# A change to a kernel

A Trainium2 kernel in raw Bass. Each change is traced through the code before it is run; then its result is given, and at the end why.

## The inputs

From the reference program:

~~~python
kernel_name = 'mk_flamingo_gated_d1_seqx_r8_6fd95e'
~~~

The reference program's inputs, by name, type and shape:

~~~text
x: float32 [32, 56, 256]
ctx_1024: float32 [32, 1500, 128]
mask_BxS2_bf1: bool [32, 1500]
g_xattn: float32 [1]
g_ffn: float32 [1]
L0_xattn_Wq: float32 [256, 2048]
L0_xattn_Wk: float32 [128, 1024]
L0_xattn_Wv: float32 [128, 1024]
L0_xattn_Wo: float32 [2048, 256]
L0_ffn_gate_w: float32 [8, 256]
L0_ffn_router_bias: float32 [8]
L0_ffn_W1: float32 [8, 256, 176]
L0_ffn_W3: float32 [8, 256, 176]
L0_ffn_W2: float32 [8, 176, 256]
L0_ffn_sw1: float32 [352, 256]
L0_ffn_sw3: float32 [352, 256]
L0_ffn_sw2: float32 [256, 352]
~~~

## The kernel

This version passes the check below. Parts that the changes do not touch are left out, as marked.

~~~python
from contextlib import ExitStack
import concourse.bass as bass
from concourse import mybir
F32, F16, BF16, U8 = mybir.dt.float32, mybir.dt.float16, mybir.dt.bfloat16, mybir.dt.uint8
ACT = mybir.ActivationFunctionType
ALU = mybir.AluOpType
AX = mybir.AxisListType
B, T, D = 32, 56, 256
S, DV = 1500, 128
H, KV, DH = 16, 8, 128
E, TOPK, INTER, NSH = 8, 2, 176, 352
NC = 12
SP = S // NC
Q = H * T
NQ = Q // 128
HALF = Q // 2
NSEG, SEG = 3, S // 3
GB = 8
G = B // GB
GT = GB * T
NT, TT = 4, GT // 4
KD = D // 128
HID = E * INTER + NSH
NH = -(-HID // 128)
HLAST = HID - (NH - 1) * 128
VC = DV + 1
EPS = 1e-5
MASKED = -1e30
WS = 64.0
NS = 256.0
LOW = 32
NPB = 4
LAG = 3
SEG_SLOTS = [(3,), (0, 2, 3), (1,), (0,), (0,), (0, 2, 3), (0, 2, 3), (0, 2, 3), (0, 2, 3), (0, 2), (), ()]
OUT_SLOTS, MAX_SLOT, ROW_SLOTS = ((3, 2), (4, 2)), (10, 0), ((10, 3), (11, 0))
N_SEG = NQ * NSEG
N_M, N_O = N_SEG + 1 + len(ROW_SLOTS), len(OUT_SLOTS)
def turn_plan(has_next, has_last):
    plan, n = [[[] for _ in range(4)] for _ in range(NC)], 0
    for k in range(NC):
        for slot in SEG_SLOTS[k] if has_next else ():
            plan[k][slot].append(("seg", n))
            n += 1
    assert n == (N_SEG if has_next else 0)
    if has_next:
        plan[MAX_SLOT[0]][MAX_SLOT[1]].append(("max", 0))
        for j, (k, slot) in enumerate(ROW_SLOTS):
            plan[k][slot].append(("row", j))
    if has_last:
        for j, (k, slot) in enumerate(OUT_SLOTS):
            plan[k][slot].append(("out", j))
    return plan
def build(nc, x, ctx, ctxT, mask, maskT, g_xattn, g_ffn, wqT, wkT, wvT, wo, gateT, rbias, w1, w3, w2, ident, blocks,
          expand, before, low, out):
    with ExitStack() as stack:
        def sb(name, shape, dt):
            return stack.enter_context(nc.sbuf_tensor(name, shape, dt))
        def ps(name, shape, dt):
            return stack.enter_context(nc.psum_tensor(name, shape, dt))
        def sem(name):
            return stack.enter_context(nc.semaphore(name))
        sc_ps = [ps(f"sc_ps{i}", [128, 2, 512], F32) for i in range(2)]
        o_ps = ps("o_ps", [128, 3, 512], F32)
        a_ps = ps("a_ps", [128, 512], F32)
        m_hl = [sb(f"m_{p}", [128, KD, H, 128], F16) for p in ("hi", "lo")]
        n_hl = [sb(f"n_{p}", [128, H, D], F16) for p in ("hi", "lo")]
        w1_hl = [sb(f"w1_{p}", [128, KD, NH * 128], F16) for p in ("hi", "lo")]
        w3_hl = [sb(f"w3_{p}", [128, KD, NH * 128], F16) for p in ("hi", "lo")]
        w2_hl = [sb(f"w2_{p}", [128, NH, D], F16) for p in ("hi", "lo")]
        gate_sb = sb("gate_sb", [128, KD, E], F32)
        bias_sb = sb("bias_sb", [128, E], F32)
        id_sb = sb("id_sb", [128, 128], F32)
# ... lines 73 to 75 left out
        gates_in = sb("gates_in", [128, 2], F32)
        gates_th = sb("gates_th", [128, 2], F32)
        gates = sb("gates", [128, 2], F32)
        nothing = sb("nothing", [128, 4], F32)
        low_rows = sb("low_rows", [64, 1], F32)
        q_all = sb("q_all", [128, GB, 2, Q], F16)
        q_st = sb("q_st", [128, 2, 2, Q], F16)
# ... lines 83 to 87 left out
        cv = [keys[:, u, 2 * S:].rearrange("p (c n) -> p c n", c=NC) for u in range(2)]
        mask_n = sb("mask_n", [128, NC], U8)
        mask_b = sb("mask_b", [128, S], BF16)
        mask_c = sb("mask_c", [128, 2, NC], F32)
        spread_w = sb("spread_w", [128, 128], BF16)
        shift_m = sb("shift_m", [128, Q], BF16)
        shift_b = sb("shift_b", [128, 2, Q], F32)
        p_f = sb("p_f", [128, 2, Q], F32)
        p_hl = sb("p_hl", [128, NPB, 2, Q], F16)
        h_hl = p_hl
        s_f = p_f[:, 0, :].rearrange("p (u n) -> p u n", u=2)
        v_f = p_f[:, 1, :].rearrange("p (u n) -> p u n", u=2)
        max_junk = sb("max_junk", [128, SEG], BF16)
        maxes = sb("maxes", [128, NQ, NSEG], F32)
        neg_max = sb("neg_max", [128, NQ], F32)
        neg_pad = sb("neg_pad", [128, 128], F32)
        max_hi = sb("max_hi", [64, 128], BF16)
        max_rest = sb("max_rest", [64, 128], F32)
        den = sb("den", [128, NQ], F32)
        rden = sb("rden", [128, NQ], F32)
        o_f = sb("o_f", [128, NQ, DV], F32)
        xg = sb("xg", [128, NT, D], F32)
        xn = sb("xn", [128, NT, D], F32)
        xt_f = o_f[:, :, :].rearrange("p j d -> p (j d)").rearrange("p (k n) -> p k n", k=KD)
        xt_hl = [sb(f"xt_{p}", [128, KD, GT], F16) for p in ("hi", "lo")]
        proj_t = xt_f
        stats = sb("stats", [128, NT, 6], F32)
# ... lines 115 to 118 left out
        r_exp = sb("r_exp", [128, NT, E], F32)
# ... lines 120 to 127 left out
        g_pad = sb("g_pad", [128, NT, 128], F32)
        g_hi = sb("g_hi", [64, GT], F16)
        g_t = sb("g_t", [128, GT], F16)
# ... lines 131 to 147 left out
        mask_ready = sem("mask_ready")
# ... lines 149 to 157 left out
        a_full = sem("a_full")
        a_used = sem("a_used")
        neg_ready = sem("neg_ready")
        shift_ready = sem("shift_ready")
        o_ready = sem("o_ready")
        ot_hi = sem("ot_hi")
        dve_m = sem("dve_m")
        dve_o = sem("dve_o")
# ... lines 166 to 185 left out
        g_ready = sem("g_ready")
# ... lines 187 to 203 left out
        N_CONSTS = 9
        N_ZERO = 8
        N_MIX = 2 * H
# ... lines 207 to 210 left out
        def mix_ps(n):
            b = banks[n % 4][:, 0:2 * 128]
            return b.rearrange("p (k n) -> p k n", k=KD) if n < H else b
        def turns_before(g, i):
            return g * ((N_M + N_O) * GB) + (i * (N_M + N_O) + (N_M if isinstance(i, int) and i == 0 else N_M - N_O))
        STEPS_M = 2
        SPLIT_CT_AT, SPLIT_C_AT = 0, 4
        def m_of(b):
            return b * STEPS_M
        def body_loop(eng, per_batch):
            def run(g):
                half = g * (GB // 2)
                per_batch(g, 0, 0, half, True, False)
                with eng.Fori(0, (GB - 2) // 2) as r:
                    per_batch(g, r * 2 + 1, 1, half + r, False, False)
                    per_batch(g, r * 2 + 2, 0, half + r + 1, False, False)
                per_batch(g, GB - 1, 1, half + (GB // 2 - 1), False, True)
            return run
# ... lines 229 to 251 left out
            def batch(g, i, u, v, first, last):
                b = g * GB + i
                sp.wait_ge(split_done, b * 2 + 1)
                sp.dma_start(ct_f[:, :], ctxT[bass.ds(b, 1)].rearrange("b d s -> (b d) s")).then_inc(ctx_in, 16)
                sp.dma_start(mask_u8[:, :], maskT[bass.ds(b, 1), :].rearrange("b s -> (b s)").partition_broadcast(128)
                             ).then_inc(ctx_in, 16)
                sp.dma_start(mask_n[0:SP, :], mask[bass.ds(b, 1), :].rearrange("b (p c) -> (b p) c", c=NC)
                             ).then_inc(ctx_in, 16)
                sp.dma_start(c_f[0:SP, :, :], ctx[bass.ds(b, 1)].rearrange("b (p c) d -> (b p) c d", c=NC)
                             ).then_inc(ctx_in, 16)
                sp.wait_ge(q_ready, g * H + H)
                if not first:
                    sp.wait_ge(scored, b * NC - NC + 1)
                sp.dma_start(q_st[:, u, :, :], q_all[:, bass.ds(i, 1), :, :].rearrange("p b u q -> p (b u) q")
                             ).then_inc(staged[u], 16)
# ... lines 267 to 286 left out
            def split_ct(b, u):
                pool.wait_ge(ct_hi_ready, b + 1)
                nc.gpsimd.tensor_tensor(ct[u][1], ct_f[:, :], ct[u][0], ALU.subtract).then_inc(split_done, 1)
            def split_c(b, u):
                pool.wait_ge(c_hi_ready, b + 1)
                nc.gpsimd.tensor_tensor(cv[u][0:SP, :, VC:], c_f[0:SP, :, :], cv[u][0:SP, :, 0:DV], ALU.subtract
                                        ).then_inc(split_done, 1)
            def batch(g, i, u, v, first, last):
                b = g * GB + i
                for k in range(NC):
                    pool.wait_ge(p_f_ready, b * NC + k + 1)
                    nc.gpsimd.tensor_tensor(p_hl[0:SP, k % NPB, 1, :], p_f[0:SP, k % 2, :], p_hl[0:SP, k % NPB, 0, :],
                                            ALU.subtract).then_inc(p_ready, 1)
                    if not last and k == SPLIT_CT_AT:
                        split_ct(b + 1, 1 - u)
                    if not last and k == SPLIT_C_AT + 1:
                        split_c(b + 1, 1 - u)
# ... lines 304 to 309 left out
        def _(act):
# ... lines 311 to 323 left out
            def layer_norm(n):
                act.wait_ge(ln_step, n * 3 + 3)
                nc.scalar.activation(sd[0:TT, :], var_eps[0:TT, :], ACT.Sqrt).then_inc(ln_sd, 1)
                for k in range(KD):
                    act.wait_ge(xt_full, n * KD + k + 1)
                    nc.scalar.activation(xt_f[:, k, :], o_ps[:, k, 0:GT], ACT.Copy)
                    nc.scalar.activation(xt_hl[0][:, k, :], o_ps[:, k, 0:GT], ACT.Copy).then_inc(xt_hi_ready, 1)
            def split_ct(b, u, first):
                act.wait_ge(ctx_in, b * 64 + 64)
                if not first:
                    act.wait_ge(scored, b * NC - NC + 1)
                nc.scalar.activation(ct[u][0], ct_f[:, :], ACT.Copy).then_inc(ct_hi_ready, 1)
            def split_c(b, u, first):
                if not first:
                    act.wait_ge(summed, b * NC - NC)
                nc.scalar.activation(cv[u][0:SP, :, 0:DV], c_f[0:SP, :, :], ACT.Copy).then_inc(c_hi_ready, 1)
            def masks(b, u):
                act.wait_ge(neg_ready, b + 1)
                nc.scalar.activation(mask_b[:, :], mask_u8[:, :], ACT.Copy, scale=-MASKED, bias=MASKED
                                     )
                nc.scalar.activation(mask_c[0:SP, u, :], mask_n[0:SP, :], ACT.Copy, scale=-MASKED, bias=MASKED
                                     ).then_inc(mask_ready, 1)
            def row_turn(b, u, j, turn):
                act.wait_ge(a_full, turn)
                nc.scalar.activation(shift_b[:, u, j * HALF:(j + 1) * HALF], a_ps[:, 0:HALF], ACT.Copy
                                     ).then_inc(a_used, 1)
            def out_turn(b, j, i_last):
                lo, hi = (0, 512) if j == 0 else (512, Q)
                act.wait_ge(a_full, i_last)
                nc.scalar.activation(q_all[:, bass.ds(b[1], 1), 0, lo:hi].rearrange("p b q -> p (b q)"),
                                     a_ps[:, 0:hi - lo], ACT.Copy).then_inc(ot_hi, 1)
            def batch(g, i, u, v, first, last):
                b = g * GB + i
                plan = turn_plan(not last, not first)
                turn, base = [0], turns_before(g, i)
                def fill(k, slots):
                    for kind, j in sum([plan[k][slot] for slot in slots], []):
                        turn[0] += 1
                        if kind == "out":
                            out_turn((b, i - 1), j, base + turn[0])
                        if kind == "row":
                            row_turn(b + 1, 1 - u, j, base + turn[0])
                for k in range(NC):
                    n = b * NC + k
                    fill(k, (0, 1))
                    if k == SPLIT_CT_AT and not last:
                        split_ct(b + 1, 1 - u, first)
                    act.wait_ge(shifted, n + 1)
                    if not (first and k < NPB):
                        act.wait_ge(summed, n - NPB + 1)
                    scores = sc_ps[k % 2][0:SP, :, 0:HALF]
                    nc.scalar.activation(p_hl[0:SP, k % NPB, 0, :].rearrange("p (a n) -> p a n", a=2), scores,
                                         ACT.Exp).then_inc(p_hi_ready, 1)
                    if not (first and k < 2):
                        act.wait_ge(p_ready, n - 1)
                    nc.scalar.activation(p_f[0:SP, k % 2, :].rearrange("p (a n) -> p a n", a=2), scores,
                                         ACT.Exp).then_inc(p_f_ready, 1)
                    fill(k, (2, 3))
                    if k == SPLIT_CT_AT and not last:
                        masks(b + 1, 1 - u)
                    if k == SPLIT_C_AT and not last:
                        split_c(b + 1, 1 - u, first)
            run = body_loop(act, batch)
            with act.Fori(0, G) as g:
# ... lines 388 to 397 left out
                split_ct(b0, 0, True)
                masks(b0, 0)
                split_c(b0, 0, True)
                for j in range(2):
                    row_turn(b0, 0, j, g * ((N_M + N_O) * GB) + N_SEG + 2 + j)
                run(g)
                for j in range(N_O):
                    out_turn((b0 + GB - 1, GB - 1), j, g * ((N_M + N_O) * GB) + (N_M + N_O) * GB - N_O + j + 1)
                for k in range(KD):
                    act.wait_ge(proj_full, g * KD + k + 1)
                    nc.scalar.activation(proj_t[:, k, :], banks[k][:, 0:GT], ACT.Copy).then_inc(proj_copied, 1)
                layer_norm(g * 2 + 1)
                act.wait_ge(logits_full, g + 1)
                nc.scalar.activation(r_exp[0:TT, :, :].rearrange("p t e -> p (t e)"), a_ps[0:TT, 0:NT * E], ACT.Exp,
                                     scale=-1.0).then_inc(r_exp_ready, 1)
                for j in range(NH):
                    act.wait_ge(h_full, g * NH + j + 1)
# ... lines 415 to 423 left out
        def _(dve):
            dve.sem_inc(neg_ready, 1)
            nc.vector.memset(shift_m[:, :], 0.0).then_inc(zeroed_dve, 1)
            nc.vector.memset(neg_pad[:, :], 0.0).then_inc(zeroed_dve, 1)
            nc.vector.memset(nothing[:, 1:3], 0.0)
            nc.vector.memset(g_pad[:, :, :], 0.0).then_inc(zeroed_dve, 1)
            dve.wait_ge(zeroed_dve, 3)
            nc.vector.memset(g_pad[:, :, E:E + 1], 1.0).then_inc(zeroed_dve, 1)
# ... lines 432 to 447 left out
            dve.wait_ge(gates_ready, 2)
            dve.wait_ge(zeroed_dve, 4)
            dve.wait_ge(consts_in, 16 * N_CONSTS)
            def carry_wait():
                nc.vector.tensor_copy(nothing[:, 1:2], nothing[:, 2:3])
            def layer_norm(n):
                for t in range(NT):
                    s = nc.vector.bn_stats(stats[0:TT, t, :], xg[0:TT, t, :])
                s.then_inc(ln_step, 1)
                dve.wait_ge(ln_step, n * 3 + 1)
                carry_wait()
                for t in range(NT):
                    s = nc.vector.bn_aggr(mv[0:TT, t, :], stats[0:TT, t, :])
                s.then_inc(ln_step, 1)
                dve.wait_ge(ln_step, n * 3 + 2)
                nc.vector.tensor_scalar(var_eps[0:TT, :], mv[0:TT, :, 1], EPS, None, ALU.add).then_inc(ln_step, 1)
                dve.wait_ge(ln_sd, n + 1)
                nc.vector.reciprocal(rstd[0:TT, :], sd[0:TT, :]).then_inc(ln_rstd, 1)
                dve.wait_ge(ln_rstd, n + 1)
                for t in range(NT):
                    nc.vector.tensor_scalar(xn[0:TT, t, :], xg[0:TT, t, :], mv[0:TT, t, 0:1], rstd[0:TT, t:t + 1],
                                            ALU.subtract, ALU.mult).then_inc(xn_ready, 1)
                for k in range(KD):
                    dve.wait_ge(xt_hi_ready, n * KD + k + 1)
                    nc.vector.tensor_tensor(xt_hl[1][:, k, :], o_ps[:, k, 0:GT], xt_hl[0][:, k, :], ALU.subtract
                                            ).then_inc(xt_ready, 1)
            def seg(b, u, n, turn):
                dve.wait_ge(a_full, turn)
                if n == 0:
                    dve.wait_ge(mask_ready, b + 1)
                carry_wait()
                j, s = n // NSEG, n % NSEG
                nc.vector.tensor_tensor_reduce(max_junk[:, :], a_ps[:, 0:SEG], mask_b[:, s * SEG:(s + 1) * SEG],
                                               1.0, -3e38, ALU.add, ALU.max, maxes[:, j, s:s + 1]
                                               ).then_inc(a_used, 1)
                return j, s
            def negate(b, turn):
                dve.wait_ge(a_used, turn)
                nc.vector.tensor_reduce(neg_max[:, :], maxes[:, :, :], AX.X, ALU.max, negate=True).then_inc(dve_m, 1)
                dve.wait_ge(dve_m, m_of(b) + 1)
                for at in (0, LOW):
                    s = nc.vector.tensor_scalar(neg_pad[:, at:at + NQ], neg_max[:, :], 1e28, None, ALU.min)
                s.then_inc(neg_ready, 1)
            def shift(b, turn):
                dve.wait_ge(a_full, turn)
                nc.vector.tensor_copy(max_hi[:, :], a_ps[0:64, 0:128]).then_inc(dve_m, 1)
                dve.wait_ge(dve_m, m_of(b) + 2)
                nc.vector.scalar_tensor_tensor(max_rest[:, :], max_hi[:, :], low_rows[:, 0:1], a_ps[0:64, 0:128],
                                               ALU.mult, ALU.add).then_inc(a_used, 1)
                dve.wait_ge(a_used, turn)
                nc.vector.tensor_tensor(shift_m[0:64, :].rearrange("p (j n) -> p j n", j=NQ), blocks_sb[:, :, :],
                                        max_rest[:, :].unsqueeze(1).broadcast_to([64, NQ, 128]), ALU.mult
                                        ).then_inc(shift_ready, 1)
            def normalise(b):
                dve.wait_ge(summed, b * NC + NC)
                six = o_ps[:, 0:2, 0:3 * VC].rearrange("p a (j n) -> p a j n", j=3)
                one = o_ps[:, 2, 0:VC]
                nc.vector.tensor_scalar(den[:, 0:6].rearrange("p (a j) -> p a j", a=2), six[:, :, :, DV], 1e-30, None,
                                        ALU.max)
                nc.vector.tensor_scalar(den[:, 6:7], one[:, DV:VC], 1e-30, None, ALU.max).then_inc(dve_o, 1)
                dve.wait_ge(dve_o, b * 2 + 1)
                nc.vector.reciprocal(rden[:, :], den[:, :]).then_inc(dve_o, 1)
                dve.wait_ge(dve_o, b * 2 + 2)
                for a in range(2):
                    nc.vector.tensor_tensor(o_f[:, 3 * a:3 * a + 3, :], six[:, a, :, 0:DV],
                                            rden[:, 3 * a:3 * a + 3].unsqueeze(2).broadcast_to([128, 3, DV]), ALU.mult)
                nc.vector.tensor_scalar(o_f[:, 6, :], one[:, 0:DV], rden[:, 6:7], None, ALU.mult).then_inc(o_ready, 1)
            def out_turn(b, i, j):
                lo, hi = (0, 512) if j == 0 else (512, Q)
                dve.wait_ge(ot_hi, b * N_O + j + 1)
                nc.vector.tensor_tensor(q_all[:, bass.ds(i, 1), 1, lo:hi].rearrange("p b q -> p (b q)"),
                                        a_ps[:, 0:hi - lo],
                                        q_all[:, bass.ds(i, 1), 0, lo:hi].rearrange("p b q -> p (b q)"),
                                        ALU.subtract).then_inc(a_used, 1)
            def add_shift(b, k, u, turns):
                dve.wait_ge(scored, b * NC + k + 2)
                if k == 0:
                    dve.wait_ge(a_used, turns)
                halves = sc_ps[k % 2][0:SP, :, 0:HALF]
                nc.vector.scalar_tensor_tensor(halves, halves, mask_c[0:SP, u, k:k + 1],
                                               shift_b[0:SP, u, :].rearrange("p (a n) -> p a n", a=2),
                                               ALU.add, ALU.add).then_inc(shifted, 1)
            def take(kind, j, g, i, u, turn):
                b = g * GB + i
                if kind == "seg":
                    seg(b + 1, 1 - u, j, turn)
                    if j == N_SEG - 1:
                        negate(b + 1, turn)
                elif kind == "max":
                    shift(b + 1, turn)
                elif kind == "out":
                    out_turn(b - 1, i - 1, j)
            def batch(g, i, u, v, first, last):
                b = g * GB + i
                plan = turn_plan(not last, not first)
                turn, base = 0, turns_before(g, i)
                for k in range(NC):
                    for slot in range(4):
                        if slot == 1:
                            if k == LAG - 1 and not first:
                                normalise(b - 1)
                            add_shift(b, k, u, base)
                        for kind, j in plan[k][slot]:
                            turn += 1
                            take(kind, j, g, i, u, base + turn)
            run = body_loop(dve, batch)
            with dve.Fori(0, G) as g:
                dve.wait_ge(x_in, g * 16 + 16)
# ... lines 556 to 561 left out
                                                   q_all[:, :, 0, at], ALU.mult, ALU.subtract).then_inc(q_ready, 1)
                b0 = g * GB
                turn0 = g * ((N_M + N_O) * GB)
                for n in range(N_SEG):
                    seg(b0, 0, n, turn0 + n + 1)
                negate(b0, turn0 + N_SEG)
                shift(b0, turn0 + N_SEG + 1)
                run(g)
                normalise(b0 + GB - 1)
                for j in range(N_O):
                    out_turn(b0 + GB - 1, GB - 1, j)
                for t in range(NT):
                    if t == 0:
                        dve.wait_ge(proj_back, g * KD + KD)
# ... lines 576 to 610 left out
                                                w_rec[0:TT, :].unsqueeze(2).broadcast_to([TT, NT, E]), ALU.mult)
                s.then_inc(gate_ready, 1)
                dve.wait_ge(g_full, g + 1)
                nc.vector.tensor_copy(g_hi[:, :], a_ps[0:64, 0:GT]).then_inc(g_ready, 1)
                dve.wait_ge(g_ready, g * 2 + 1)
                nc.vector.scalar_tensor_tensor(g_t[0:64, :], g_hi[:, :], low_rows[:, 0:1], a_ps[0:64, 0:GT],
                                               ALU.mult, ALU.add).then_inc(g_ready, 1)
                for j in range(NH):
                    n = g * NH + j
# ... lines 620 to 631 left out
                                            ALU.subtract).then_inc(h_ready, 1)
                dve.wait_ge(h_used, g * NH + NH)
                for t in range(NT):
                    acc = (o_ps[0:TT, 2, :] if t < 2 else a_ps[0:TT, :])[:, (t % 2) * D:(t % 2 + 1) * D]
                    nc.vector.scalar_tensor_tensor(xg[0:TT, t, :], acc, gates[0:TT, 1:2], xg[0:TT, t, :],
                                                   ALU.mult, ALU.add).then_inc(y_ready, 1)
        @block.tensor
        def _(pe):
            def product(outs, lhs, rhs, first=True, last=True, **kw):
                mm = None
                for n, (a, c) in enumerate(((0, 0), (0, 1), (1, 0))):
                    mm = nc.tensor.matmul(outs, lhs[a], rhs[c], start=first and n == 0, stop=last and n == 2, **kw)
                return mm
# ... lines 645 to 662 left out
            def layer_norm(n):
                pe.wait_ge(xn_ready, n * NT + NT)
                for k in range(KD):
                    for t in range(NT):
                        mm = nc.tensor.transpose(o_ps[:, k, t * TT:(t + 1) * TT], xn[0:TT, t, k * 128:(k + 1) * 128],
                                                 id_sb[0:TT, 0:TT])
                    mm.then_inc(xt_full, 1)
                pe.wait_ge(xt_ready, n * KD + KD)
            def take(kind, j, g, i, u, v, turn, turn_free=True):
                b = g * GB + i
                if turn_free:
                    pe.wait_ge(a_used, turn - 1)
                if kind == "seg":
                    if j == 0:
                        pe.wait_ge(ct_hi_ready, b + 2)
                        pe.wait_ge(staged[1 - u], (v + u + 1) * 16)
                    t, s = j // NSEG, j % NSEG
                    mm = nc.tensor.matmul(a_ps[:, 0:SEG], q_st[:, 1 - u, 0, t * 128:(t + 1) * 128],
                                          ct[1 - u][0][:, s * SEG:(s + 1) * SEG], start=True, stop=True)
                elif kind == "row":
                    if j == 0:
                        pe.wait_ge(shift_ready, b + 2)
                    mm = nc.tensor.matmul(a_ps[:, 0:HALF], spread_w[:, :], shift_m[:, j * HALF:(j + 1) * HALF],
                                          start=True, stop=True)
                elif kind == "max":
                    pe.wait_ge(neg_ready, b + 3)
                    mm = nc.tensor.transpose(a_ps[:, 0:128], neg_pad[:, :], id_sb[:, :])
                else:
                    if j == 0:
                        pe.wait_ge(o_ready, b)
                    for t in (range(0, 4) if j == 0 else range(4, NQ)):
                        mm = nc.tensor.transpose(a_ps[:, (t % 4) * 128:(t % 4 + 1) * 128], o_f[:, t, :], id_sb[:, :])
                mm.then_inc(a_full, 1)
            def scores(b, k, u, v, first, slot0):
                n = b * NC + k
                if not (first and k < 2):
                    pe.wait_ge(p_f_ready, n - 1)
                if k == 0:
                    pe.wait_ge(split_done, b * 2 + 2)
                keys_k = slice(k * SP, (k + 1) * SP)
                for n_pass, (kp, qp) in enumerate(((0, 0), (0, 1), (1, 0))):
                    for a in range(2):
                        mm = nc.tensor.matmul(sc_ps[k % 2][0:SP, a, 0:HALF], ct[u][kp][:, keys_k],
                                              q_st[:, u, qp, a * HALF:(a + 1) * HALF], start=n_pass == 0, stop=n_pass == 2)
                    if n_pass == 0:
                        slot0()
                mm.then_inc(scored, 1)
            def weighted(b, k, u, first, slot2):
                pe.wait_ge(p_ready, b * NC + k + 1)
                if k == 0:
                    pe.wait_ge(split_done, b * 2 + 3)
                    if not first:
                        pe.wait_ge(o_ready, b)
                hi, lo = p_hl[0:SP, k % NPB, 0, :], p_hl[0:SP, k % NPB, 1, :]
                for t in range(NQ):
                    q = slice(t * 128, (t + 1) * 128)
                    to = o_ps[:, t // 3, (t % 3) * VC:(t % 3 + 1) * VC]
                    for n, (p, c, w) in enumerate(((hi, 0, VC), (hi, VC, DV), (lo, 0, VC))):
                        mm = nc.tensor.matmul(to[:, 0:w], p[:, q], cv[u][0:SP, k, c:c + w],
                                              start=k == 0 and t % 3 == 0 and n == 0, stop=k == NC - 1 and n == 2,
                                              skip_group_check=True)
                    if t == 3:
                        slot2()
                mm.then_inc(summed, 1)
            def batch(g, i, u, v, first, last):
                b = g * GB + i
                plan = turn_plan(not last, not first)
                base = turns_before(g, i)
                before = [0]
                def fill(k, slot):
                    for kind, j in plan[k][slot]:
                        before[0] += 1
                        take(kind, j, g, i, u, v, base + before[0])
                for k in range(NC):
                    if k == LAG - 1 and not first:
                        weighted(b - 1, NC - 1, 1 - u, False, lambda: None)
                    scores(b, k, u, v, first, lambda: fill(k, 0))
                    fill(k, 1)
                    if k >= LAG:
                        weighted(b, k - LAG, u, first, lambda: fill(k, 2))
                    elif k < LAG - 1 and not first:
                        weighted(b - 1, NC - LAG + k, 1 - u, False, lambda: fill(k, 2))
                    else:
                        fill(k, 2)
                    fill(k, 3)
            run = body_loop(pe, batch)
            with pe.Fori(0, G) as g:
# ... lines 750 to 757 left out
                b0 = g * GB
                turn0 = g * ((N_M + N_O) * GB)
                pe.wait_ge(q_ready, g * H + H)
                for n, (kind, j) in enumerate([("seg", j) for j in range(N_SEG)] + [("max", 0), ("row", 0), ("row", 1)]):
                    take(kind, j, g, -1, 1, g * (GB // 2) - 1, turn0 + n + 1, n > 0)
                run(g)
                for k in range(NC - LAG, NC):
                    weighted(b0 + GB - 1, k, 1, False, lambda: None)
                for j in range(N_O):
                    take("out", j, g, GB, 0, 0, turn0 + (N_M + N_O) * GB - N_O + j + 1)
                pe.wait_ge(a_used, turn0 + (N_M + N_O) * GB)
                for k in range(KD):
                    for h in range(H):
# ... lines 771 to 780 left out
                layer_norm(g * 2 + 1)
                for t in range(NT):
                    for k in range(KD):
                        mm = nc.tensor.matmul(a_ps[0:TT, t * E:(t + 1) * E], xt_f[:, k, t * TT:(t + 1) * TT],
                                              gate_sb[:, k, :], start=k == 0, stop=k == KD - 1)
                mm.then_inc(logits_full, 1)
                pe.wait_ge(gate_ready, g + 1)
                for t in range(NT):
                    mm = nc.tensor.transpose(a_ps[:, t * TT:(t + 1) * TT], g_pad[0:TT, t, :], id_sb[0:TT, 0:TT])
                mm.then_inc(g_full, 1)
                pe.wait_ge(g_ready, g * 2 + 2)
                def down(j):
                    pe.wait_ge(h_ready, g * NH + j + 1)
                    for t in range(NT):
                        acc = (o_ps[0:TT, 2, :] if t < 2 else a_ps[0:TT, :])[:, (t % 2) * D:(t % 2 + 1) * D]
                        hid = [h_hl[:, j % 2, p, t * TT:(t + 1) * TT] for p in range(2)]
                        mm = product(acc, hid, [w[:, j, :] for w in w2_hl], j == 0 and t % 2 == 0, j == NH - 1,
                                     skip_group_check=True)
                    mm.then_inc(h_used, 1)
# ... lines 800 to 813 left out
def kernel(x, ctx_1024, mask_BxS2_bf1, g_xattn, g_ffn, L0_xattn_Wq, L0_xattn_Wk, L0_xattn_Wv, L0_xattn_Wo,
# ... lines 815 to 819 left out
    def lay(a):
        return np.ascontiguousarray(a)
# ... lines 822 to 832 left out
    before = np.zeros((128, E * E), np.float32)
# ... lines 834 to 857 left out
    aps = {n: nc.dram_tensor(f"in_{n}", a.shape, mb.dt.from_np(a.dtype), kind="ExternalInput").ap()
           for n, a in arrays.items()}
    out = nc.dram_tensor("out", (B * T, D), F32, kind="ExternalOutput").ap()
# ... lines 861 to 864 left out
~~~

## The check

Each version is built for the chip and then run in the instruction-level simulator with its race detector on. The run must end, and the outputs must be finite and agree with the reference within bounds. A version can fail by a data race, a semaphore race, a deadlock, NaN or inf, wrong values, a read of memory that it has not written, or a refusal by the build. The simulator fills memory that was never written with NaN and refuses most reads of bytes that still belong to an earlier tile. The race detector takes semaphore waits and drains, with what follows from them, as order. Queue order serves between TensorE's matmuls and transposes, except in the row-tile case below; on another engine it does not order a compute instruction's write after an earlier compute instruction's read, whatever the distance. It also counts as data races, when nothing orders them, two engines on one PSUM bank and 32-partition quadrant, reads included; two matmuls from different row tiles of one tiling mode into one bank and quadrant; and two Pool instructions in which different Q7 cores both read or both write the same 16 partitions, the cores being counted from each operand's start partition. A wait on an engine's compute instruction covers its earlier compute instructions. Most reads of SBUF or PSUM bytes last written under another tensor's name are refused, padding included.

## Change 1, to the kernel above

~~~diff
--- before.py
+++ after.py
@@ -24,6 +24,7 @@
 NH = -(-HID // 128)
 HLAST = HID - (NH - 1) * 128
 VC = DV + 1
+CUT = 512 - 3 * VC
 EPS = 1e-5
 MASKED = -1e30
 WS = 64.0
@@ -31,10 +32,11 @@
 LOW = 32
 NPB = 4
 LAG = 3
-SEG_SLOTS = [(3,), (0, 2, 3), (1,), (0,), (0,), (0, 2, 3), (0, 2, 3), (0, 2, 3), (0, 2, 3), (0, 2), (), ()]
-OUT_SLOTS, MAX_SLOT, ROW_SLOTS = ((3, 2), (4, 2)), (10, 0), ((10, 3), (11, 0))
+SEG_SLOTS = [(3,), (0, 2, 3), (), (0, 3), (0, 3), (0, 2, 3), (0, 2), (0, 2), (0, 2, 3), (0, 2), (0,), ()]
+OUT_SLOTS, MAX_SLOT, ROW_SLOTS = ((3, 2), (4, 2)), (10, 3), ((11, 2), (11, 3))
 N_SEG = NQ * NSEG
 N_M, N_O = N_SEG + 1 + len(ROW_SLOTS), len(OUT_SLOTS)
+PROLOGUE = [("seg", j) for j in range(N_SEG)] + [("max", 0), ("row", 0), ("row", 1)]
 def turn_plan(has_next, has_last):
     plan, n = [[[] for _ in range(4)] for _ in range(NC)], 0
     for k in range(NC):
@@ -60,8 +62,8 @@
         def sem(name):
             return stack.enter_context(nc.semaphore(name))
         sc_ps = [ps(f"sc_ps{i}", [128, 2, 512], F32) for i in range(2)]
-        o_ps = ps("o_ps", [128, 3, 512], F32)
-        a_ps = ps("a_ps", [128, 512], F32)
+        o_ps = ps("o_ps", [128, 2, 512], F32)
+        a_ps = ps("a_ps", [128, 2, 512], F32)
         m_hl = [sb(f"m_{p}", [128, KD, H, 128], F16) for p in ("hi", "lo")]
         n_hl = [sb(f"n_{p}", [128, H, D], F16) for p in ("hi", "lo")]
         w1_hl = [sb(f"w1_{p}", [128, KD, NH * 128], F16) for p in ("hi", "lo")]
@@ -76,7 +78,7 @@
         gates_in = sb("gates_in", [128, 2], F32)
         gates_th = sb("gates_th", [128, 2], F32)
         gates = sb("gates", [128, 2], F32)
-        nothing = sb("nothing", [128, 4], F32)
+        nothing = sb("nothing", [128, 5], F32)
         low_rows = sb("low_rows", [64, 1], F32)
         q_all = sb("q_all", [128, GB, 2, Q], F16)
         q_st = sb("q_st", [128, 2, 2, Q], F16)
@@ -97,7 +99,6 @@
         h_hl = p_hl
         s_f = p_f[:, 0, :].rearrange("p (u n) -> p u n", u=2)
         v_f = p_f[:, 1, :].rearrange("p (u n) -> p u n", u=2)
-        max_junk = sb("max_junk", [128, SEG], BF16)
         maxes = sb("maxes", [128, NQ, NSEG], F32)
         neg_max = sb("neg_max", [128, NQ], F32)
         neg_pad = sb("neg_pad", [128, 128], F32)
@@ -108,6 +109,7 @@
         o_f = sb("o_f", [128, NQ, DV], F32)
         xg = sb("xg", [128, NT, D], F32)
         xn = sb("xn", [128, NT, D], F32)
+        max_junk = [xn[:, 2 * a:2 * a + 2, :].rearrange("p t d -> p (t d)")[:, 0:SEG] for a in range(2)]
         xt_f = o_f[:, :, :].rearrange("p j d -> p (j d)").rearrange("p (k n) -> p k n", k=KD)
         xt_hl = [sb(f"xt_{p}", [128, KD, GT], F16) for p in ("hi", "lo")]
         proj_t = xt_f
@@ -343,15 +345,11 @@
                                      )
                 nc.scalar.activation(mask_c[0:SP, u, :], mask_n[0:SP, :], ACT.Copy, scale=-MASKED, bias=MASKED
                                      ).then_inc(mask_ready, 1)
-            def row_turn(b, u, j, turn):
+            def out_turn(b, j, turn, a):
+                lo, hi = (0, 512) if j == 0 else (512, Q)
                 act.wait_ge(a_full, turn)
-                nc.scalar.activation(shift_b[:, u, j * HALF:(j + 1) * HALF], a_ps[:, 0:HALF], ACT.Copy
-                                     ).then_inc(a_used, 1)
-            def out_turn(b, j, i_last):
-                lo, hi = (0, 512) if j == 0 else (512, Q)
-                act.wait_ge(a_full, i_last)
                 nc.scalar.activation(q_all[:, bass.ds(b[1], 1), 0, lo:hi].rearrange("p b q -> p (b q)"),
-                                     a_ps[:, 0:hi - lo], ACT.Copy).then_inc(ot_hi, 1)
+                                     a_ps[:, a, 0:hi - lo], ACT.Copy).then_inc(ot_hi, 1)
             def batch(g, i, u, v, first, last):
                 b = g * GB + i
                 plan = turn_plan(not last, not first)
@@ -360,9 +358,7 @@
                     for kind, j in sum([plan[k][slot] for slot in slots], []):
                         turn[0] += 1
                         if kind == "out":
-                            out_turn((b, i - 1), j, base + turn[0])
-                        if kind == "row":
-                            row_turn(b + 1, 1 - u, j, base + turn[0])
+                            out_turn((b, i - 1), j, base + turn[0], (turn[0] - 1) % 2)
                 for k in range(NC):
                     n = b * NC + k
                     fill(k, (0, 1))
@@ -398,17 +394,15 @@
                 split_ct(b0, 0, True)
                 masks(b0, 0)
                 split_c(b0, 0, True)
-                for j in range(2):
-                    row_turn(b0, 0, j, g * ((N_M + N_O) * GB) + N_SEG + 2 + j)
                 run(g)
                 for j in range(N_O):
-                    out_turn((b0 + GB - 1, GB - 1), j, g * ((N_M + N_O) * GB) + (N_M + N_O) * GB - N_O + j + 1)
+                    out_turn((b0 + GB - 1, GB - 1), j, g * ((N_M + N_O) * GB) + (N_M + N_O) * GB - N_O + j + 1, j)
                 for k in range(KD):
                     act.wait_ge(proj_full, g * KD + k + 1)
                     nc.scalar.activation(proj_t[:, k, :], banks[k][:, 0:GT], ACT.Copy).then_inc(proj_copied, 1)
                 layer_norm(g * 2 + 1)
                 act.wait_ge(logits_full, g + 1)
-                nc.scalar.activation(r_exp[0:TT, :, :].rearrange("p t e -> p (t e)"), a_ps[0:TT, 0:NT * E], ACT.Exp,
+                nc.scalar.activation(r_exp[0:TT, :, :].rearrange("p t e -> p (t e)"), a_ps[0:TT, 0, 0:NT * E], ACT.Exp,
                                      scale=-1.0).then_inc(r_exp_ready, 1)
                 for j in range(NH):
                     act.wait_ge(h_full, g * NH + j + 1)
@@ -425,7 +419,7 @@
             dve.sem_inc(neg_ready, 1)
             nc.vector.memset(shift_m[:, :], 0.0).then_inc(zeroed_dve, 1)
             nc.vector.memset(neg_pad[:, :], 0.0).then_inc(zeroed_dve, 1)
-            nc.vector.memset(nothing[:, 1:3], 0.0)
+            nc.vector.memset(nothing[:, 4:5], 0.0)
             nc.vector.memset(g_pad[:, :, :], 0.0).then_inc(zeroed_dve, 1)
             dve.wait_ge(zeroed_dve, 3)
             nc.vector.memset(g_pad[:, :, E:E + 1], 1.0).then_inc(zeroed_dve, 1)
@@ -448,14 +442,14 @@
             dve.wait_ge(gates_ready, 2)
             dve.wait_ge(zeroed_dve, 4)
             dve.wait_ge(consts_in, 16 * N_CONSTS)
-            def carry_wait():
-                nc.vector.tensor_copy(nothing[:, 1:2], nothing[:, 2:3])
+            def carry_wait(column):
+                nc.vector.tensor_copy(nothing[:, column:column + 1], nothing[:, 4:5])
             def layer_norm(n):
                 for t in range(NT):
                     s = nc.vector.bn_stats(stats[0:TT, t, :], xg[0:TT, t, :])
                 s.then_inc(ln_step, 1)
                 dve.wait_ge(ln_step, n * 3 + 1)
-                carry_wait()
+                carry_wait(3)
                 for t in range(NT):
                     s = nc.vector.bn_aggr(mv[0:TT, t, :], stats[0:TT, t, :])
                 s.then_inc(ln_step, 1)
@@ -471,13 +465,14 @@
                     dve.wait_ge(xt_hi_ready, n * KD + k + 1)
                     nc.vector.tensor_tensor(xt_hl[1][:, k, :], o_ps[:, k, 0:GT], xt_hl[0][:, k, :], ALU.subtract
                                             ).then_inc(xt_ready, 1)
-            def seg(b, u, n, turn):
-                dve.wait_ge(a_full, turn)
+            def seg(b, n, turn, a):
                 if n == 0:
                     dve.wait_ge(mask_ready, b + 1)
-                carry_wait()
+                    carry_wait(2)
+                dve.wait_ge(a_full, turn)
+                carry_wait(a)
                 j, s = n // NSEG, n % NSEG
-                nc.vector.tensor_tensor_reduce(max_junk[:, :], a_ps[:, 0:SEG], mask_b[:, s * SEG:(s + 1) * SEG],
+                nc.vector.tensor_tensor_reduce(max_junk[a], a_ps[:, a, 0:SEG], mask_b[:, s * SEG:(s + 1) * SEG],
                                                1.0, -3e38, ALU.add, ALU.max, maxes[:, j, s:s + 1]
                                                ).then_inc(a_used, 1)
                 return j, s
@@ -488,11 +483,14 @@
                 for at in (0, LOW):
                     s = nc.vector.tensor_scalar(neg_pad[:, at:at + NQ], neg_max[:, :], 1e28, None, ALU.min)
                 s.then_inc(neg_ready, 1)
-            def shift(b, turn):
+            def row(b, u, j, turn, a):
                 dve.wait_ge(a_full, turn)
-                nc.vector.tensor_copy(max_hi[:, :], a_ps[0:64, 0:128]).then_inc(dve_m, 1)
+                nc.vector.tensor_copy(shift_b[:, u, j * HALF:(j + 1) * HALF], a_ps[:, a, 0:HALF]).then_inc(a_used, 1)
+            def shift(b, turn, a):
+                dve.wait_ge(a_full, turn)
+                nc.vector.tensor_copy(max_hi[:, :], a_ps[0:64, a, 0:128]).then_inc(dve_m, 1)
                 dve.wait_ge(dve_m, m_of(b) + 2)
-                nc.vector.scalar_tensor_tensor(max_rest[:, :], max_hi[:, :], low_rows[:, 0:1], a_ps[0:64, 0:128],
+                nc.vector.scalar_tensor_tensor(max_rest[:, :], max_hi[:, :], low_rows[:, 0:1], a_ps[0:64, a, 0:128],
                                                ALU.mult, ALU.add).then_inc(a_used, 1)
                 dve.wait_ge(a_used, turn)
                 nc.vector.tensor_tensor(shift_m[0:64, :].rearrange("p (j n) -> p j n", j=NQ), blocks_sb[:, :, :],
@@ -501,22 +499,24 @@
             def normalise(b):
                 dve.wait_ge(summed, b * NC + NC)
                 six = o_ps[:, 0:2, 0:3 * VC].rearrange("p a (j n) -> p a j n", j=3)
-                one = o_ps[:, 2, 0:VC]
+                one = [o_ps[:, 0, 3 * VC:], o_ps[:, 1, 3 * VC:3 * VC + VC - CUT]]
                 nc.vector.tensor_scalar(den[:, 0:6].rearrange("p (a j) -> p a j", a=2), six[:, :, :, DV], 1e-30, None,
                                         ALU.max)
-                nc.vector.tensor_scalar(den[:, 6:7], one[:, DV:VC], 1e-30, None, ALU.max).then_inc(dve_o, 1)
+                nc.vector.tensor_scalar(den[:, 6:7], one[1][:, DV - CUT:VC - CUT], 1e-30, None, ALU.max).then_inc(dve_o, 1)
                 dve.wait_ge(dve_o, b * 2 + 1)
                 nc.vector.reciprocal(rden[:, :], den[:, :]).then_inc(dve_o, 1)
                 dve.wait_ge(dve_o, b * 2 + 2)
                 for a in range(2):
                     nc.vector.tensor_tensor(o_f[:, 3 * a:3 * a + 3, :], six[:, a, :, 0:DV],
                                             rden[:, 3 * a:3 * a + 3].unsqueeze(2).broadcast_to([128, 3, DV]), ALU.mult)
-                nc.vector.tensor_scalar(o_f[:, 6, :], one[:, 0:DV], rden[:, 6:7], None, ALU.mult).then_inc(o_ready, 1)
-            def out_turn(b, i, j):
+                nc.vector.tensor_scalar(o_f[:, 6, 0:CUT], one[0], rden[:, 6:7], None, ALU.mult)
+                nc.vector.tensor_scalar(o_f[:, 6, CUT:DV], one[1][:, 0:DV - CUT], rden[:, 6:7], None, ALU.mult
+                                        ).then_inc(o_ready, 1)
+            def out_turn(b, i, j, a):
                 lo, hi = (0, 512) if j == 0 else (512, Q)
                 dve.wait_ge(ot_hi, b * N_O + j + 1)
                 nc.vector.tensor_tensor(q_all[:, bass.ds(i, 1), 1, lo:hi].rearrange("p b q -> p (b q)"),
-                                        a_ps[:, 0:hi - lo],
+                                        a_ps[:, a, 0:hi - lo],
                                         q_all[:, bass.ds(i, 1), 0, lo:hi].rearrange("p b q -> p (b q)"),
                                         ALU.subtract).then_inc(a_used, 1)
             def add_shift(b, k, u, turns):
@@ -527,16 +527,18 @@
                 nc.vector.scalar_tensor_tensor(halves, halves, mask_c[0:SP, u, k:k + 1],
                                                shift_b[0:SP, u, :].rearrange("p (a n) -> p a n", a=2),
                                                ALU.add, ALU.add).then_inc(shifted, 1)
-            def take(kind, j, g, i, u, turn):
-                b = g * GB + i
+            def take(kind, j, g, i, u, base, n):
+                b, turn, a = g * GB + i, base + n, (n - 1) % 2
                 if kind == "seg":
-                    seg(b + 1, 1 - u, j, turn)
+                    seg(b + 1, j, turn, a)
                     if j == N_SEG - 1:
                         negate(b + 1, turn)
                 elif kind == "max":
-                    shift(b + 1, turn)
+                    shift(b + 1, turn, a)
+                elif kind == "row":
+                    row(b + 1, 1 - u, j, turn, a)
                 elif kind == "out":
-                    out_turn(b - 1, i - 1, j)
+                    out_turn(b - 1, i - 1, j, a)
             def batch(g, i, u, v, first, last):
                 b = g * GB + i
                 plan = turn_plan(not last, not first)
@@ -549,7 +551,7 @@
                             add_shift(b, k, u, base)
                         for kind, j in plan[k][slot]:
                             turn += 1
-                            take(kind, j, g, i, u, base + turn)
+                            take(kind, j, g, i, u, base, turn)
             run = body_loop(dve, batch)
             with dve.Fori(0, G) as g:
                 dve.wait_ge(x_in, g * 16 + 16)
@@ -562,14 +564,12 @@
                                                    q_all[:, :, 0, at], ALU.mult, ALU.subtract).then_inc(q_ready, 1)
                 b0 = g * GB
                 turn0 = g * ((N_M + N_O) * GB)
-                for n in range(N_SEG):
-                    seg(b0, 0, n, turn0 + n + 1)
-                negate(b0, turn0 + N_SEG)
-                shift(b0, turn0 + N_SEG + 1)
+                for n, (kind, j) in enumerate(PROLOGUE):
+                    take(kind, j, g, -1, 1, turn0, n + 1)
                 run(g)
                 normalise(b0 + GB - 1)
                 for j in range(N_O):
-                    out_turn(b0 + GB - 1, GB - 1, j)
+                    out_turn(b0 + GB - 1, GB - 1, j, j)
                 for t in range(NT):
                     if t == 0:
                         dve.wait_ge(proj_back, g * KD + KD)
@@ -611,9 +611,9 @@
                                                 w_rec[0:TT, :].unsqueeze(2).broadcast_to([TT, NT, E]), ALU.mult)
                 s.then_inc(gate_ready, 1)
                 dve.wait_ge(g_full, g + 1)
-                nc.vector.tensor_copy(g_hi[:, :], a_ps[0:64, 0:GT]).then_inc(g_ready, 1)
+                nc.vector.tensor_copy(g_hi[:, :], a_ps[0:64, 0, 0:GT]).then_inc(g_ready, 1)
                 dve.wait_ge(g_ready, g * 2 + 1)
-                nc.vector.scalar_tensor_tensor(g_t[0:64, :], g_hi[:, :], low_rows[:, 0:1], a_ps[0:64, 0:GT],
+                nc.vector.scalar_tensor_tensor(g_t[0:64, :], g_hi[:, :], low_rows[:, 0:1], a_ps[0:64, 0, 0:GT],
                                                ALU.mult, ALU.add).then_inc(g_ready, 1)
                 for j in range(NH):
                     n = g * NH + j
@@ -632,7 +632,7 @@
                                             ALU.subtract).then_inc(h_ready, 1)
                 dve.wait_ge(h_used, g * NH + NH)
                 for t in range(NT):
-                    acc = (o_ps[0:TT, 2, :] if t < 2 else a_ps[0:TT, :])[:, (t % 2) * D:(t % 2 + 1) * D]
+                    acc = a_ps[0:TT, t // 2, (t % 2) * D:(t % 2 + 1) * D]
                     nc.vector.scalar_tensor_tensor(xg[0:TT, t, :], acc, gates[0:TT, 1:2], xg[0:TT, t, :],
                                                    ALU.mult, ALU.add).then_inc(y_ready, 1)
         @block.tensor
@@ -668,30 +668,30 @@
                                                  id_sb[0:TT, 0:TT])
                     mm.then_inc(xt_full, 1)
                 pe.wait_ge(xt_ready, n * KD + KD)
-            def take(kind, j, g, i, u, v, turn, turn_free=True):
-                b = g * GB + i
-                if turn_free:
-                    pe.wait_ge(a_used, turn - 1)
+            def take(kind, j, g, i, u, v, base, n, banks_free=False):
+                b, a = g * GB + i, (n - 1) % 2
+                if not banks_free:
+                    pe.wait_ge(a_used, base + (n - 2))
                 if kind == "seg":
                     if j == 0:
                         pe.wait_ge(ct_hi_ready, b + 2)
                         pe.wait_ge(staged[1 - u], (v + u + 1) * 16)
                     t, s = j // NSEG, j % NSEG
-                    mm = nc.tensor.matmul(a_ps[:, 0:SEG], q_st[:, 1 - u, 0, t * 128:(t + 1) * 128],
+                    mm = nc.tensor.matmul(a_ps[:, a, 0:SEG], q_st[:, 1 - u, 0, t * 128:(t + 1) * 128],
                                           ct[1 - u][0][:, s * SEG:(s + 1) * SEG], start=True, stop=True)
                 elif kind == "row":
                     if j == 0:
                         pe.wait_ge(shift_ready, b + 2)
-                    mm = nc.tensor.matmul(a_ps[:, 0:HALF], spread_w[:, :], shift_m[:, j * HALF:(j + 1) * HALF],
+                    mm = nc.tensor.matmul(a_ps[:, a, 0:HALF], spread_w[:, :], shift_m[:, j * HALF:(j + 1) * HALF],
                                           start=True, stop=True)
                 elif kind == "max":
                     pe.wait_ge(neg_ready, b + 3)
-                    mm = nc.tensor.transpose(a_ps[:, 0:128], neg_pad[:, :], id_sb[:, :])
+                    mm = nc.tensor.transpose(a_ps[:, a, 0:128], neg_pad[:, :], id_sb[:, :])
                 else:
                     if j == 0:
                         pe.wait_ge(o_ready, b)
                     for t in (range(0, 4) if j == 0 else range(4, NQ)):
-                        mm = nc.tensor.transpose(a_ps[:, (t % 4) * 128:(t % 4 + 1) * 128], o_f[:, t, :], id_sb[:, :])
+                        mm = nc.tensor.transpose(a_ps[:, a, (t % 4) * 128:(t % 4 + 1) * 128], o_f[:, t, :], id_sb[:, :])
                 mm.then_inc(a_full, 1)
             def scores(b, k, u, v, first, slot0):
                 n = b * NC + k
@@ -716,11 +716,14 @@
                 hi, lo = p_hl[0:SP, k % NPB, 0, :], p_hl[0:SP, k % NPB, 1, :]
                 for t in range(NQ):
                     q = slice(t * 128, (t + 1) * 128)
-                    to = o_ps[:, t // 3, (t % 3) * VC:(t % 3 + 1) * VC]
+                    pieces = [(t // 3, (t % 3) * VC, 0, VC)] if t < 6 else [(0, 3 * VC, 0, CUT), (1, 3 * VC, CUT, VC)]
                     for n, (p, c, w) in enumerate(((hi, 0, VC), (hi, VC, DV), (lo, 0, VC))):
-                        mm = nc.tensor.matmul(to[:, 0:w], p[:, q], cv[u][0:SP, k, c:c + w],
-                                              start=k == 0 and t % 3 == 0 and n == 0, stop=k == NC - 1 and n == 2,
-                                              skip_group_check=True)
+                        for bank, at, c0, c1 in pieces:
+                            c1 = min(c1, w)
+                            mm = nc.tensor.matmul(o_ps[:, bank, at:at + c1 - c0], p[:, q],
+                                                  cv[u][0:SP, k, c + c0:c + c1],
+                                                  start=k == 0 and t in (0, 3) and n == 0,
+                                                  stop=k == NC - 1 and n == 2, skip_group_check=True)
                     if t == 3:
                         slot2()
                 mm.then_inc(summed, 1)
@@ -732,7 +735,7 @@
                 def fill(k, slot):
                     for kind, j in plan[k][slot]:
                         before[0] += 1
-                        take(kind, j, g, i, u, v, base + before[0])
+                        take(kind, j, g, i, u, v, base, before[0])
                 for k in range(NC):
                     if k == LAG - 1 and not first:
                         weighted(b - 1, NC - 1, 1 - u, False, lambda: None)
@@ -758,13 +761,13 @@
                 b0 = g * GB
                 turn0 = g * ((N_M + N_O) * GB)
                 pe.wait_ge(q_ready, g * H + H)
-                for n, (kind, j) in enumerate([("seg", j) for j in range(N_SEG)] + [("max", 0), ("row", 0), ("row", 1)]):
-                    take(kind, j, g, -1, 1, g * (GB // 2) - 1, turn0 + n + 1, n > 0)
+                for n, (kind, j) in enumerate(PROLOGUE):
+                    take(kind, j, g, -1, 1, g * (GB // 2) - 1, turn0, n + 1, banks_free=n < 2)
                 run(g)
                 for k in range(NC - LAG, NC):
                     weighted(b0 + GB - 1, k, 1, False, lambda: None)
                 for j in range(N_O):
-                    take("out", j, g, GB, 0, 0, turn0 + (N_M + N_O) * GB - N_O + j + 1)
+                    take("out", j, g, GB, 0, 0, turn0 + (N_M + N_O) * GB - N_O, j + 1)
                 pe.wait_ge(a_used, turn0 + (N_M + N_O) * GB)
                 for k in range(KD):
                     for h in range(H):
@@ -781,18 +784,18 @@
                 layer_norm(g * 2 + 1)
                 for t in range(NT):
                     for k in range(KD):
-                        mm = nc.tensor.matmul(a_ps[0:TT, t * E:(t + 1) * E], xt_f[:, k, t * TT:(t + 1) * TT],
+                        mm = nc.tensor.matmul(a_ps[0:TT, 0, t * E:(t + 1) * E], xt_f[:, k, t * TT:(t + 1) * TT],
                                               gate_sb[:, k, :], start=k == 0, stop=k == KD - 1)
                 mm.then_inc(logits_full, 1)
                 pe.wait_ge(gate_ready, g + 1)
                 for t in range(NT):
-                    mm = nc.tensor.transpose(a_ps[:, t * TT:(t + 1) * TT], g_pad[0:TT, t, :], id_sb[0:TT, 0:TT])
+                    mm = nc.tensor.transpose(a_ps[:, 0, t * TT:(t + 1) * TT], g_pad[0:TT, t, :], id_sb[0:TT, 0:TT])
                 mm.then_inc(g_full, 1)
                 pe.wait_ge(g_ready, g * 2 + 2)
                 def down(j):
                     pe.wait_ge(h_ready, g * NH + j + 1)
                     for t in range(NT):
-                        acc = (o_ps[0:TT, 2, :] if t < 2 else a_ps[0:TT, :])[:, (t % 2) * D:(t % 2 + 1) * D]
+                        acc = a_ps[0:TT, t // 2, (t % 2) * D:(t % 2 + 1) * D]
                         hid = [h_hl[:, j % 2, p, t * TT:(t + 1) * TT] for p in range(2)]
                         mm = product(acc, hid, [w[:, j, :] for w in w2_hl], j == 0 and t % 2 == 0, j == NH - 1,
                                      skip_group_check=True)
~~~

### Trace

1. Hunks in order.
- `CUT = 512 - 387 = 125`.
- New slot tables: segs per k 1,3,0,2,2,3,2,2,3,2,1,0 = 21 = `N_SEG`; max at (10,3), rows at (11,2), (11,3); `PROLOGUE` has 24 turns.
- `o_ps` 3→2 banks, `a_ps` 1→2 banks; PSUM stays 4+2+2 = 8.
- `nothing` gets 5 columns; `max_junk` becomes two fp32 views of `xn`.
- ACT loses `row_turn` and its `a_used` increments; `out_turn`, `r_exp` take a bank index.
- DVE: memset of column 4; `carry_wait(column)`; `seg` reordered; new `row`; `normalise` reads tile 6 in two pieces; `take` picks bank `(n - 1) % 2`.
- PE: `take` waits `a_used >= base + n - 2`; tile 6 is split over banks 0 and 1; `down` uses both `a_ps` banks.
- `banks` is left out and no hunk touches it.

2. Turn counts. `N_M + N_O` = 26, 208 per group. Bases: prologue 0, i=0 24, i=1 48, i=2 74, i=7 204 with 2 turns, tail 206 with 2. All are even, so the bank alternates across batch borders. All three engines walk the plan in (k, slot) order, so n agrees. For a middle batch: k3 holds seg n=5, out n=6 (bank 1), seg n=7; k4 holds seg 8, out 9 (bank 0), seg 10. `a_used` is now raised by DVE alone, once per turn, in turn order. PE turn n waits for turn n-2, the last reader of its bank. For an out turn, ACT's read precedes `ot_hi`, which DVE's `out_turn` waits on before raising `a_used`. Bank reuse is closed by `pe.wait_ge(a_used, base + (n - 2))`.

3. Deadlock? DVE per k: slot 0, `add_shift(k)`, slots 1 to 3. PE issues slot 0 inside `scores(k)`, needing only turns of earlier k on DVE. At k=10 the last seg is slot 0, `negate` follows, and PE's max at slot 3 waits `neg_ready >= b + 3` (initial 1, prologue 1, batch 0 gives 3). At k=11 `weighted(b, 8)` reaches `slot2` and waits `shift_ready`, raised by DVE's `shift` after the max turn, which PE has already issued. ACT's out turn at (3,2) comes after its exp of k=3 and waits for PE's `weighted(b, 0)`, which needs `p_ready` of k=0 and `o_ready` from `normalise` at DVE k=2. `add_shift(k=0)` waits `a_used >= base`, which the two row turns deliver on DVE itself. No cycle appears.

4. Accumulation in `weighted`. `start` fires at k=0 for t=0 (bank 0) and t=3 (bank 1). The Trainium skill, PSUM — Partial Sum Buffer, states that a first matmul clears the written-bits of the whole bank and later ones overwrite where the bit is clear. Tile 6 writes bank 0 columns 387:512 and bank 1 columns 387:391, after both starts: n=0 overwrites, the rest add. For w=128 the second piece is c0=125, c1=128, three columns, source `c + 125:c + 128` = 254:257. `normalise` reads the denominator at `one[1][:, 3:4]` and values 125:128 at `one[1][:, 0:3]`. Columns match.

5. `shift_b` written by DVE `row`. The earlier readers of half `1 - u` are `add_shift` of batch b-1; PE's `scores(b, k)` waits `p_f_ready`, which follows `shifted`, and `row` waits `a_full`. Ordered through that chain.

6. `max_junk[a]` written at turns n-2 and n. `a_full >= n` follows PE's wait on `a_used >= n - 2`, so the second write is ordered behind the first. The alias with `xn` keeps the tensor name; PE's transposes of `xn` precede its turn-1 matmul, and `a_full` covers them. `maxes` against `negate` of the previous batch: `mask_ready` follows ACT's wait on `neg_ready`. These hold.

7. `carry_wait` columns. Writers: column a per seg, column 2 at n=0, column 3 in `layer_norm`. Is the column-a copy at seg turn n ordered behind the previous write of that column? That write sits before the reduce of turn n-2 or earlier, whose `a_used` increment covers it, and `a_full >= n` follows. Prologue turns 1 and 2 skip the `a_used` wait, but PE has waited `a_used >= turn0 + 208` in the previous group. Column 2 and column 3 writes are separated by many self waits. The read of column 4 follows its memset, which `zeroed_dve >= 3` covers through the later `g_pad` memset; `gates_ready` and `zeroed_dve >= 4` add nothing against it. Other users of `nothing` may lie in left-out lines.

8. `mask_b` rewrite by ACT `masks(b + 1)` waits `neg_ready >= b + 2`, raised after the last seg of that mask; the first seg reader waits `mask_ready`. `masks` sits at ACT k=0 after `fill(k, (2, 3))`, which at k=0 holds only a seg, ignored by ACT. Unchanged chain, still closed.

9. `shift` at turn T (max, bank a): copy, self wait on `dve_m`, second read raising `a_used`. PE's row 0 at T+1 waits `a_used >= T - 1` and `shift_ready`; row 1 at T+2 reuses bank a and waits `a_used >= T`. `neg_pad` is rewritten by the next `negate` after `a_used >= turn`, which follows a later `a_full` than the transpose. `shift_m` is rewritten after an `a_full` later than both row matmuls. Nothing open here.

10. Two out turns in the tail use banks 0 and 1. PE turn 207 waits `a_used >= 205`, turn 208 waits 206. In batch 7 only two turns exist, n=1 (bank 0, 205) and n=2 (bank 1, 206); ACT and DVE compute the same bank. ACT reading bank 1 while DVE reads bank 0 is no conflict. `q_all` high part is read by DVE after `ot_hi`.

11. `o_f` against the out transposes. `normalise(b)` rewrites `o_f` after `summed >= b * NC + NC`, a PE instruction later than the transposes of batch b-1. The extra `tensor_scalar` writes disjoint columns, and `o_ready` stays on the last instruction.

12. Semaphore race on `a_full`? One incrementing engine, monotone. `a_used` likewise. Waits on `base + n - 2` are values reached by one known increment.

13. Phase borders. `down` now writes `a_ps` bank 1, last read by DVE's tail `out_turn`, covered by `a_used >= turn0 + 208`; bank 0 is covered by `g_ready >= g * 2 + 2`. `start` is at j=0 for t=0 and t=2, one per bank. The next prologue's turns 1 and 2 write both banks with no `a_used` wait. The previous readers are DVE's final `acc` reads; `pe.wait_ge(q_ready, g * H + H)` is on later DVE instructions and covers them. `banks[n % 4]` needs four banks; its definition is left out, so its use of `o_ps` or `a_ps` cannot be traced.

14. Operand legality. The reduce now writes fp32 `[128, 500]` into SBUF, contiguous over two rows of `xn` within a partition (512 elements). DVE `row` copies 448 fp32 from PSUM to SBUF. Matmul pieces of 125, 4 and 3 columns stay within a bank. `base + (n - 2)` with n=1 adds a negative constant to a register expression; at i=0 the value is 23, and the prologue's first two turns skip it, so it never goes below zero at run time.

15. Weighing. No printed line yields a fault certain on any schedule. The riskiest new access is PE writing one `a_ps` bank two turns after its last reader, closed by `pe.wait_ge(a_used, base + (n - 2))` with even bases. The residual risks are a race in an untraced border, and the left-out `banks` line. The forecast is a pass.

Verdict before the run: it passes the check (chance of passing: 66 in 100).

### Result

The version passed the check.

## Why change 1 passed

A near version failed with a data race:

~~~text
RaceCondition: Single-core race (core 0)
WRITE(nothing) without proper synchronization with prior op WRITE(nothing) which is DVE instruction #77, but this WRITE is only synchronized with DVE instructions through #76.
Prior Instruction I-1519 : DVE TensorCopy wait:S[mask_ready]>=R[DVE_tmp_1516] out=[dt.float32@nothing_set+1:[[4, 128], [1, 1]]] in=[dt.float32@nothing_set+2:[[4, 128], [1, 1]]] 
Current Instruction I-1524 : DVE TensorCopy wait:S[a_full]>=R[DVE_tmp_1521] out=[dt.float32@nothing_set+1:[[4, 128], [1, 1]]] in=[dt.float32@nothing_set+2:[[4, 128], [1, 1]]] 
~~~

From that version to this one (the hunks that bear on the fault; 2 others are left out):

~~~diff
--- before.py
+++ after.py
@@ -79,5 +79,5 @@
         gates_th = sb("gates_th", [128, 2], F32)
         gates = sb("gates", [128, 2], F32)
-        nothing = sb("nothing", [128, 4], F32)
+        nothing = sb("nothing", [128, 5], F32)
         low_rows = sb("low_rows", [64, 1], F32)
         q_all = sb("q_all", [128, GB, 2, Q], F16)
@@ -420,5 +420,5 @@
             nc.vector.memset(shift_m[:, :], 0.0).then_inc(zeroed_dve, 1)
             nc.vector.memset(neg_pad[:, :], 0.0).then_inc(zeroed_dve, 1)
-            nc.vector.memset(nothing[:, 1:3], 0.0)
+            nc.vector.memset(nothing[:, 4:5], 0.0)
             nc.vector.memset(g_pad[:, :, :], 0.0).then_inc(zeroed_dve, 1)
             dve.wait_ge(zeroed_dve, 3)
@@ -443,6 +443,6 @@
             dve.wait_ge(zeroed_dve, 4)
             dve.wait_ge(consts_in, 16 * N_CONSTS)
-            def carry_wait():
-                nc.vector.tensor_copy(nothing[:, 1:2], nothing[:, 2:3])
+            def carry_wait(column):
+                nc.vector.tensor_copy(nothing[:, column:column + 1], nothing[:, 4:5])
             def layer_norm(n):
                 for t in range(NT):
@@ -450,5 +450,5 @@
                 s.then_inc(ln_step, 1)
                 dve.wait_ge(ln_step, n * 3 + 1)
-                carry_wait()
+                carry_wait(3)
                 for t in range(NT):
                     s = nc.vector.bn_aggr(mv[0:TT, t, :], stats[0:TT, t, :])
@@ -467,10 +467,11 @@
                                             ).then_inc(xt_ready, 1)
             def seg(b, n, turn, a):
-                dve.wait_ge(a_full, turn)
                 if n == 0:
                     dve.wait_ge(mask_ready, b + 1)
-                carry_wait()
+                    carry_wait(2)
+                dve.wait_ge(a_full, turn)
+                carry_wait(a)
                 j, s = n // NSEG, n % NSEG
-                nc.vector.tensor_tensor_reduce(max_junk[:, :], a_ps[:, a, 0:SEG], mask_b[:, s * SEG:(s + 1) * SEG],
+                nc.vector.tensor_tensor_reduce(max_junk[a], a_ps[:, a, 0:SEG], mask_b[:, s * SEG:(s + 1) * SEG],
                                                1.0, -3e38, ALU.add, ALU.max, maxes[:, j, s:s + 1]
                                                ).then_inc(a_used, 1)
~~~

The easiest place to break was DVE scratch that every seg turn writes. In the passing kernel `pe.wait_ge(a_used, turn - 1)` protected it: each `a_full` wait followed the previous turn's reduce, which covers the `carry_wait()` copy issued before it. With two banks PE waits only `a_used >= base + (n - 2)`, so `a_full >= turn` orders a DVE write behind turn n-2, not behind turn n-1.

The near version wrote `nothing[:, 1:2]` in every seg turn. I-1519 waits on `mask_ready`, so it is the copy of the seg with `n == 0`. I-1524 waits on `a_full` and writes the same column, so it is the copy of a following seg. The first such pair to run is prologue turns 1 and 2, where `banks_free=n < 2` in this change skips the `a_used` wait altogether. It is synchronized only through #76, and the earlier write is #77. The message fits the check's rule: two DVE instructions that write the same bytes need a wait that covers the first or an explicit drain between them, and queue order does not count.

This version holds because `carry_wait(a)` gives each bank its own column, so writes to one column lie at least two turns apart, inside the chain `a_used`, PE, `a_full`. `carry_wait(2)` and `carry_wait(3)` use further columns, and the source moves to `nothing[:, 4:5]`. `max_junk[a]` splits the reduce output in the same way; a single buffer would likely race too. The run settles nothing about the chip.

The trace in hindsight. The forecast was right. Step 7 decided it, by asking whether each column-a copy is ordered behind the previous write of that column and closing it through turn n-2. It rested on the even bases of step 2 (24, 48, 74, 204, 206, recounted); step 6 did the same for `max_junk[a]`. Step 15 ranked reuse of the `a_ps` banks as riskiest, while the near version broke on the scratch column, which that wait does not order between adjacent turns. Step 7 (other users of `nothing`) and step 13 (`banks`, last readers of `a_ps` bank 1) rested on left-out lines; the pass settles those doubts for the simulator only.

To carry over. When a buffer is doubled and the producer's wait moves from turn n-1 to turn n-2, list every write that the consumer engine repeats each turn, junk outputs and wait-carrying copies included. Check that each target alternates with the buffer or has its own semaphore chain.
